# A change to a kernel

A Trainium2 kernel in raw Bass. Each change is traced through the code before it is run; then its result is given, and at the end why.

## The inputs

From the reference program:

~~~python
kernel_name = 'mk_decoder_postln_d1_seqx_r8_f72ed7'
~~~

The reference program's inputs, by name, type and shape:

~~~text
x: float32 [16, 64, 128]
ctx_1024: float32 [16, 64, 128]
L0_attn_W1: float32 [128, 384]
L0_attn_b1: float32 [384]
L0_attn_W2: float32 [128, 128]
L0_attn_b2: float32 [128]
L0_xattn_wq: float32 [128, 128]
L0_xattn_bq: float32 [128]
L0_xattn_wk: float32 [128, 128]
L0_xattn_bk: float32 [128]
L0_xattn_wv: float32 [128, 128]
L0_xattn_bv: float32 [128]
L0_xattn_wo: float32 [128, 128]
L0_xattn_bo: float32 [128]
L0_ffn_norm1_w: float32 [128]
L0_ffn_Wq: float32 [128, 128]
L0_ffn_Wk: float32 [128, 32]
L0_ffn_Wv: float32 [128, 32]
L0_ffn_Wo: float32 [128, 128]
L0_ffn_norm2_w: float32 [128]
L0_ffn_router_w: float32 [128, 8]
L0_ffn_router_b: float32 [8]
L0_ffn_W1: float32 [8, 128, 512]
L0_ffn_b1: float32 [8, 512]
L0_ffn_W2: float32 [8, 128, 512]
L0_ffn_b2: float32 [8, 512]
L0_ffn_W3: float32 [8, 512, 128]
L0_ffn_b3: float32 [8, 128]
~~~

## The kernel

This version passes the check below. Parts that the changes do not touch are left out, as marked.

~~~python
from contextlib import ExitStack
import numpy as np
import concourse.bass as bass
from concourse import mybir
F32 = mybir.dt.float32
BF16 = mybir.dt.bfloat16
I32 = mybir.dt.int32
ALU = mybir.AluOpType
ACT = mybir.ActivationFunctionType
AX = mybir.AxisListType
P = 128
D = 128
S = 64
B = 16
NT = B * S // P
HD = 8
NP = 8
NQ = 4
FF = 512
NE = 8
SCALE = float(HD) ** -0.5
STAGES = 3
STEPS = STAGES * NT
RT_EXP = 12
LN_EPS = 1e-5
RMS_EPS = 1e-6
UP = 2 * FF + 2 * 4
NG = 26
NJ = 24
C_ID = 0
C_I2 = C_ID + P
C_MASK = C_I2 + S
C_COS = C_MASK + 512
C_SIN = C_COS + D
C_MA = C_SIN + D
C_M8 = C_MA + 2
C_IOTA = C_M8 + NQ
C_TRI = C_IOTA + P
C_J = C_TRI + P
C_K = C_J + NG
C_LT = C_K + NE
C_P = C_LT + NE * NE
C_T = C_P + 1
C_ORD = C_T + 2 * NT
C_END = C_ORD + NE
def decoder_kernel(nc, t_in, consts, out):
    ctx = ExitStack()
    with ctx:
        def sb(name, shape, dt=F32):
            return ctx.enter_context(nc.sbuf_tensor(name, shape, dt))
        def sem(name):
            return ctx.enter_context(nc.semaphore(name))
        bank = [ctx.enter_context(nc.psum_tensor(f"bank{i}", [P, 512], F32)) for i in range(8)]
        ps_score = [bank[0], bank[1]]
        ps_pt = [bank[2], bank[3]]
        ps_xt, ps_qkv, ps_o, ps_y = bank[4], bank[5], bank[6], bank[7]
        ps_v = ps_xt[:, 2 * P:3 * P]
        cst = sb("cst", [P, C_END])
        ident = cst[:, C_ID:C_ID + P]
        fold2 = cst[:, C_I2:C_I2 + S]
        mask_a = cst[:, C_MA:C_MA + 2]
        mask_p = cst[:, C_M8:C_M8 + NQ]
        same_q = sb("same_q", [P, P], BF16)
        mask_bf = sb("mask_bf", [P, 512], BF16)
        ones_bf = sb("ones_bf", [3, P], BF16)
        early = sb("early", [P, 4, NT, D])
        x_tok, c_tok, res_b = early[:, 0], early[:, 1], early[:, 2:4]
# ... lines 68 to 81 left out
        bias_row = sb("bias_row", [P, 2, D])
        w_norm = sb("w_norm", [P, 2, D])
        rope_c = sb("rope_c", [P, D])
        rope_s = sb("rope_s", [P, D])
        xt = sb("xt", [P, 2, 2, P])
        q2 = sb("q2", [P, 3, 2, 2, S])
        kt = sb("kt", [P, 2, P])
        k2 = sb("k2", [P, 3, 2, NQ, S])
        vbd = sb("vbd", [P, 4, 2, 4, 80])
        ones_d = sb("ones_d", [P, 2, 32])
        s_sb = sb("s_sb", [P, 2, 512])
        p_sb = sb("p_sb", [P, 2, 512])
        pt_sb = sb("pt_sb", [P, 2, 512])
        smax = sb("smax", [P, 2, NP])
        rsum = sb("rsum", [P, 2, P])
        ot_sb = sb("ot_sb", [P, 2, P])
        stats = sb("stats", [P, 2, 6])
        mv = sb("mv", [P, 2, 2])
        rstd = sb("rstd", [P, 2, 5])
        half_neg = sb("half_neg", [P, 1])
        silu_first = sb("silu_first", [P, 1])
        all_in = sb("all_in", [P, 1])
        rope_a = sb("rope_a", [P, D])
        rope_b = sb("rope_b", [P, D])
# ... lines 106 to 146 left out
        xgt = sb("xgt", [P, 2, P])
        silu, ht = s_sb, pt_sb
        eo = sb("eo", [P, NJ, D])
        yg = sb("yg", [P, 2 * NT, D])
        acc = xr
        fstats = sb("fstats", [P, NT, 6])
        fmv = sb("fmv", [P, NT, 2])
        frstd = sb("frstd", [P, NT, 2])
        base = x2
        y_out = x1
        in_cst = sem("in_cst")
        in_x = sem("in_x")
        in_ctx = sem("in_ctx")
        in_w = sem("in_w")
        in_wx = sem("in_wx")
        in_b = sem("in_b")
        in_w3rd = sem("in_w3rd")
        in_moe = sem("in_moe")
        in_brow = sem("in_brow")
        out_done = sem("out_done")
        c_base = sem("c_base")
        c_bf = sem("c_bf")
        c_wq = sem("c_wq")
        c_wkv = sem("c_wkv")
        c_zero = sem("c_zero")
        c_bqa = sem("c_bqa")
        c_rope = sem("c_rope")
        c_resb = sem("c_resb")
        c_bparts = sem("c_bparts")
        c_half = sem("c_half")
        c_hot = sem("c_hot")
        pe_wx = sem("pe_wx")
        pe_xt = sem("pe_xt")
        pe_qkv = sem("pe_qkv")
        pe_s = sem("pe_s")
        pe_pt = sem("pe_pt")
        pe_o = sem("pe_o")
        pe_vb = sem("pe_vb")
        d_vb = sem("d_vb")
        pe_y = sem("pe_y")
        a_wx = sem("a_wx")
        a_xt = sem("a_xt")
        a_q = sem("a_q")
        a_k = sem("a_k")
        a_pt = sem("a_pt")
        a_sq = sem("a_sq")
        d_mx = sem("d_mx")
        d_s = sem("d_s")
        a_v = sem("a_v")
        d_rs = sem("d_rs")
        d_o = sem("d_o")
        d_res = sem("d_res")
        d_st = sem("d_st")
        d_mv = sem("d_mv")
        a_x = sem("a_x")
        d_ra = sem("d_ra")
# ... lines 203 to 240 left out
        xm_d = nc.dram_tensor("xm_scratch", (NT * P, D), F32, kind="Internal").ap()
        y_d = nc.dram_tensor("y_scratch", (NJ * P, D), F32, kind="Internal").ap()
        block = ctx.enter_context(nc.Block())
        def rstd_sum(n):
            return mv[:, n % 2, 0:1]
        def cnt_rs(n):
            return n + 1 if n < NT else (NT + 2 * (n - NT + 1) if n < 2 * NT else 3 * NT + (n - 2 * NT + 1))
        @block.sync
        def _(sp):
            tiles = "(t c) s e -> (c s) t e"
            sp.dma_start(x_tok[:, :, :], t_in["x"].rearrange(tiles, c=2)).then_inc(in_x, 16)
            sp.dma_start(w_raw[:, :], t_in["L0_attn_W1"]).then_inc(in_w, 16)
            sp.dma_start(w_o[:, 0, :], t_in["L0_attn_W2"]).then_inc(in_w, 16)
            b1 = t_in["L0_attn_b1"].rearrange("(h c d) -> c h d", c=3, d=HD)
            for c in range(3):
                sp.dma_start(bias_col[:, 0, c:c + 1], b1[c].rearrange("h (d u) -> h d u", u=1)).then_inc(in_b, 16)
            for c, n in enumerate(("bq", "bk", "bv")):
                sp.dma_start(bias_col[:, 1, c:c + 1],
                             t_in["L0_xattn_" + n].rearrange("(d u) -> d u", u=1)).then_inc(in_b, 16)
            for r, n in ((bias_row[:, 0, :], "L0_attn_b2"), (bias_row[:, 1, :], "L0_xattn_bo"),
                         (w_norm[:, 0, :], "L0_ffn_norm1_w"), (w_norm[:, 1, :], "L0_ffn_norm2_w")):
                sp.dma_start(r, t_in[n].rearrange("(a e) -> a e", a=1).to_broadcast([P, D])).then_inc(in_w3rd, 16)
            sp.dma_start(w_q[:, 2, :], t_in["L0_ffn_Wq"]).then_inc(in_w3rd, 16)
            sp.dma_start(w_o[:, 2, :], t_in["L0_ffn_Wo"]).then_inc(in_w3rd, 16)
            sp.dma_start(wkv_raw[:, 0, :], t_in["L0_ffn_Wk"]).then_inc(in_w3rd, 16)
            sp.dma_start(wkv_raw[:, 1, :], t_in["L0_ffn_Wv"]).then_inc(in_w3rd, 16)
            sp.dma_start(b_raw[:, :], t_in["L0_ffn_b3"]).then_inc(in_w3rd, 16)
            sp.dma_start(c_tok[:, :, :], t_in["ctx_1024"].rearrange(tiles, c=2)).then_inc(in_ctx, 16)
            sp.dma_start(w_up[:, :, 0:FF], t_in["L0_ffn_W1"].rearrange("e d f -> d e f")).then_inc(in_moe, 16)
            sp.dma_start(w_up[:, :, FF:2 * FF], t_in["L0_ffn_W2"].rearrange("e d f -> d e f")).then_inc(in_moe, 16)
            for k, n in enumerate(("b1", "b2")):
                sp.dma_start(bt_raw[:, k, :], t_in["L0_ffn_" + n].rearrange("e (c f) -> (e c) f", f=P)).then_inc(in_moe, 16)
            for e in range(NE):
                sp.dma_start(w3[:, e, :, :],
                             t_in["L0_ffn_W3"][e].rearrange("(c f) d -> f c d", f=P)).then_inc(in_moe, 16)
            sp.dma_start(rw[:, :], t_in["L0_ffn_router_w"]).then_inc(in_moe, 16)
            sp.dma_start(rb[:, :], t_in["L0_ffn_router_b"].rearrange("(a e) -> a e", a=1)
                         .to_broadcast([P, NE])).then_inc(in_moe, 16)
            sp.wait_ge(c_bparts, 5)
            for k, part in enumerate((b_hi, b_mid, b_lo)):
                sp.dma_start(b_row[k:k + 1, :, :], part[:, :]).then_inc(in_brow, 16)
            sp.wait_ge(c_zero, 9)
            sp.dma_start(y_d.rearrange("(a q) e -> q a e", q=P), eo[:, :, :]).then_inc(y_zero, 16)
            for t in range(NT):
                sp.wait_ge(d_xm, t + 1)
                sp.dma_start(xm_d[t * P:(t + 1) * P, :], xm[:, t, :]).then_inc(xm_out, 16)
            sp.wait_ge(y_zero, 16)
            sp.wait_ge(d_ex, 1)
            last = sp.value_load(last_i[0:1, 0:1], min_val=NT - 1, max_val=NJ // 2 - 1)
            with sp.Fori(0, last + 1) as i:
                sp.wait_ge(d_eo, 2 * i + 2)
                sp.dma_start(y_d.rearrange("(a q) e -> q a e", q=P)[:, bass.ds(i * 2, 2), :],
                             eo[:, bass.ds(i * 2, 2), :]).then_inc(y_out_s, 16)
            for t in range(NT):
                sp.wait_ge(d_fin, t + 1)
                sp.dma_start(out.rearrange(tiles, c=2)[:, t, :], y_out[:, t, :]).then_inc(out_done, 16)
            sp.wait_ge(out_done, 16 * NT)
        MOE_LOADS = 16 * (2 + 2 + NE + 2)
        @block.gpsimd
        def _(pool):
            g = nc.gpsimd
            g.memset(half_neg[:, :], -0.5).then_inc(c_half, 1)
            pool.wait_ge(in_cst, 16)
            pool.wait_ge(in_b, 96)
            pool.wait_ge(c_zero, 8)
            for s in range(3):
                for a in range(2):
                    g.tensor_tensor(bias_qa[:, s, a:a + 1], bias_col[:, s, 0:1], mask_a[:, a:a + 1],
                                    ALU.mult).then_inc(c_bqa, 1)
            def first_residual():
                pool.wait_ge(in_x, 16)
                pool.wait_ge(d_vb, 2)
                g.tensor_tensor(res_b[:, 0, :, :], x_tok[:, :, :],
                                bias_row[:, 0:1, :].to_broadcast([P, NT, D]), ALU.add).then_inc(c_resb, 1)
            def late_setup(i):
                if i < 2:
                    r, c = ((rope_c, C_COS), (rope_s, C_SIN))[i]
                    g.tensor_tensor(r[:, :], cst[:, c:c + D], w_norm[:, 0, :], ALU.mult).then_inc(c_rope, 1)
                elif i < 4:
                    g.tensor_copy((w_k, w_v)[i - 2][:, 2, :].rearrange("e (g r d) -> e g r d", r=4, d=HD),
                                  wkv_raw[:, i - 2, :].rearrange("e (g u d) -> e g u d", u=1, d=HD)
                                  .to_broadcast([P, 4, 4, HD])).then_inc(c_wkv, 1)
                else:
                    if i > 4:
# ... lines 325 to 330 left out
            def expand_keys(n):
                pool.wait_ge(a_k, n + 1)
                if n >= 3:
                    pool.wait_ge(pe_s, 2 * (n - 2))
                g.tensor_tensor(
                    k2[:, n % 3, :, :, :],
                    kt[:, n % 2, :].rearrange("c (b u k) -> c b u k", b=2, u=1).to_broadcast([P, 2, NQ, S]),
                    mask_p.rearrange("c (v p u) -> c v p u", v=1, u=1).to_broadcast([P, 2, NQ, S]),
                    ALU.mult).then_inc(g_k2, 1)
            links = [0]
            def link():
                links[0] += 1
                pool.wait_ge(g_rq, links[0])
            def row_scale(n):
                s, i = n // NT, n % 2
                r = rstd[:, i, :]
                if s < 2:
                    pool.wait_ge(d_mv, n + 1)
                    if n >= 2:
                        pool.wait_ge(a_x, n - 1)
                        if n - 2 >= NT:
                            pool.wait_ge(d_ra, 2 * (n - 2 - NT + 1))
                    g.tensor_scalar(r[:, 0:1], mv[:, i, 1:2], LN_EPS, None, ALU.add).then_inc(g_rq, 1)
                    link()
                    g.tensor_tensor(r[:, 1:2], r[:, 0:1], half_neg[:, :], ALU.pow).then_inc(g_rq, 1)
                    link()
                    g.tensor_scalar(r[:, 4:5], mv[:, i, 0:1], r[:, 1:2], -1.0, ALU.mult, ALU.mult).then_inc(g_rs, 1)
                    if s == 1:
                        pool.wait_ge(g_rs, cnt_rs(n) - 1)
                        g.tensor_tensor(r[:, 2:3], r[:, 1:2], r[:, 1:2], ALU.mult).then_inc(g_rq, 1)
                        link()
                        g.tensor_tensor(r[:, 2:3], r[:, 2:3], mv[:, i, 1:2], ALU.mult).then_inc(g_rq, 1)
                        link()
                        g.tensor_scalar(r[:, 2:3], r[:, 2:3], RMS_EPS, None, ALU.add).then_inc(g_rq, 1)
                        link()
                        g.tensor_tensor(r[:, 3:4], r[:, 2:3], half_neg[:, :], ALU.pow).then_inc(g_rs, 1)
                else:
                    pool.wait_ge(a_sq, n - 2 * NT + 1)
                    pool.wait_ge(d_ra, 2 * NT)
                    if n - 2 >= 2 * NT:
                        pool.wait_ge(d_xm, n - 2 - 2 * NT + 1)
                    g.tensor_scalar(r[:, 0:1], rstd_sum(n), 1.0 / D, RMS_EPS, ALU.mult, ALU.add).then_inc(g_rq, 1)
                    link()
                    g.tensor_tensor(r[:, 1:2], r[:, 0:1], half_neg[:, :], ALU.pow).then_inc(g_rs, 1)
            def rotate(n):
                t = n - NT
                if 0 <= t < NT:
                    pool.wait_ge(d_ra, 2 * (t + 1))
                    ra = rope_a[:, :].rearrange("q (h e) -> q h e", e=2)
                    rbb = rope_b[:, :].rearrange("q (h e) -> q h e", e=2)
                    half = D // 2
                    g.tensor_tensor(xr[:, t, 0:half], ra[:, :, 0], rbb[:, :, 1], ALU.subtract).then_inc(g_xr, 1)
                    g.tensor_tensor(xr[:, t, half:D], rbb[:, :, 0], ra[:, :, 1], ALU.add).then_inc(g_xr, 1)
            def add_bias(n):
                if n < NT:
                    pool.wait_ge(a_x, n + 1)
                    g.tensor_tensor(res_b[:, 1, n, :], x1[:, n, :], bias_row[:, 1, :], ALU.add).then_inc(c_resb, 1)
            def last_scale(a, b):
                pool.wait_ge(d_fmv, b)
                g.tensor_scalar(frstd[:, a:b, 0], fmv[:, a:b, 1], LN_EPS, None, ALU.add).then_inc(g_feps, 1)
                pool.wait_ge(g_feps, 1 if a == 0 else 2)
                g.tensor_tensor(frstd[:, a:b, 1], frstd[:, a:b, 0], half_neg[:, :].to_broadcast([P, b - a]),
                                ALU.pow).then_inc(g_frs, 1)
# ... lines 394 to 418 left out
            pool.wait_ge(y_out_s, last * 16 + 16)
            g.tensor_tensor(all_in[:, :], half_neg[:, :], half_neg[:, :], ALU.mult).then_inc(g_all, 1)
            pool.wait_ge(g_all, 1)
            for t in range(NT):
# ... lines 423 to 428 left out
        def _(pe):
            mm = nc.tensor.matmul
            def turn(o, i, idn):
                return mm(o, i, idn, start=True, stop=True, is_transpose=True)
            def turn_x(n):
                s, t = n // NT, n % NT
                if s == 0:
                    pe.wait_ge(in_x, 16)
                elif s == 1:
                    pe.wait_ge(a_x, t + 1)
                    pe.wait_ge(in_ctx, 16)
                else:
                    pe.wait_ge(g_xr, 2 * (t + 1))
                if n >= 1:
                    pe.wait_ge(a_xt, n)
                    pe.wait_ge(a_v, 4 * n)
                src = (x_tok, x1, xr)[s]
                m = turn(ps_xt[:, 0:P], src[:, t, :], ident)
                if s == 1:
                    m = turn(ps_xt[:, P:2 * P], c_tok[:, t, :], ident)
                m.then_inc(pe_xt, 1)
            def project(n):
                s, i = n // NT, n % 2
                pe.wait_ge(a_xt, n + 1)
                if n >= 1:
                    pe.wait_ge(a_q, 2 * n)
                    pe.wait_ge(a_k, n)
                    pe.wait_ge(a_v, 4 * n)
                if n == 0:
                    pe.wait_ge(c_wq, 3)
                if n == NT:
                    pe.wait_ge(a_wx, 1)
                if n == 2 * NT:
                    pe.wait_ge(c_wkv, 2)
                kv = xt[:, i, 1 if s == 1 else 0, :]
                mm(ps_qkv[:, 0:P], w_q[:, s, :], xt[:, i, 0, :], start=True, stop=True)
                mm(ps_qkv[:, P:2 * P], w_k[:, s, :], kv, start=True, stop=True)
                mm(ps_v, kv, w_v[:, s, :], start=True, stop=True).then_inc(pe_qkv, 1)
            def scores(n):
                i = n % 3
                pe.wait_ge(a_q, 2 * (n + 1))
                pe.wait_ge(g_k2, n + 1)
                for h in range(2):
                    if n >= 1:
                        pe.wait_ge(d_s, 2 * n - 1 + h)
                    c = slice(h * S, (h + 1) * S)
                    mm(ps_score[h][:, :], same_q[c, :], mask_bf[c, :], start=True, stop=False)
                for b in range(2):
                    for h in range(2):
                        c = slice(h * S, (h + 1) * S)
                        k = mm(ps_score[h][:, b * 256:(b + 1) * 256],
                               q2[c, i, b, :, :].rearrange("c a q -> c (a q)"),
                               k2[c, i, b, :, :].rearrange("c p k -> c (p k)"), start=False, stop=(b == 1))
                        if b == 1:
                            k.then_inc(pe_s, 1)
            def turn_p(n, b):
                m = 2 * n + b
                pe.wait_ge(d_s, m + 1)
                if m >= 2:
                    pe.wait_ge(a_pt, m - 1)
                for j in range(4):
                    k = turn(ps_pt[b][:, j * P:(j + 1) * P], s_sb[:, b, j * P:(j + 1) * P], ident)
                k.then_inc(pe_pt, 1)
            def values(n):
                i = n % 4
                pe.wait_ge(a_pt, 2 * n + 2)
                pe.wait_ge(a_v, 4 * (n + 1))
                if n >= 1:
                    pe.wait_ge(d_o, n)
                for a in range(2):
                    for j in range(4):
                        h, jj = j // 2, j % 2
                        p = pt_sb[:, h, :].rearrange("k (b j a q) -> k b j a q", b=2, j=2, a=2)
                        mm(ps_o[32 * j:32 * j + 32, P:2 * P], ones_d[:, a, :], p[:, :, jj, a, :],
                           start=(a == 0), stop=(a == 1))
                for b in range(2):
                    for a in range(2):
                        for j in range(4):
                            h, jj = j // 2, j % 2
                            c = (2 * b + jj) * P + a * S
                            k = mm(ps_o[32 * j:32 * j + 32, b * S:(b + 1) * S], vbd[:, i, b, j, a * 32:(a + 1) * 32],
                                   pt_sb[:, h, c:c + S], start=(a == 0), stop=(a == 1))
                k.then_inc(pe_o, 1)
            def out_proj(n):
                s, t, i = n // NT, n % NT, n % 2
                if n == 0:
                    pe.wait_ge(d_vb, 2)
                if n >= 1:
                    pe.wait_ge(a_x, min(n, 2 * NT))
                if n >= 2 * NT + 1:
                    pe.wait_ge(d_res, t)
                if s < 2:
                    pe.wait_ge(c_resb, 1 if s == 0 else t + 2)
                    mm(ps_y[:, 0:P], ident, res_b[:, s, t, :], start=True, stop=False)
                pe.wait_ge(d_o, n + 1)
                mm(ps_y[:, 0:P], ot_sb[:, i, :], w_o[:, s, :], start=(s == 2), stop=True).then_inc(pe_y, 1)
            def value_bias():
                pe.wait_ge(in_b, 96)
                pe.wait_ge(in_w, 32)
                for s in range(2):
                    k = mm(ps_y[:, s * P:(s + 1) * P], bias_col[:, s, 2:3].to_broadcast([P, P]), w_o[:, s, :],
                           start=True, stop=True)
                k.then_inc(pe_vb, 1)
            def route_turn(h):
                for t in range(4 * h, 4 * h + 4):
                    pe.wait_ge(d_xm, t + 1)
                    k = turn(ps_pt[h][:, (t % 4) * P:(t % 4 + 1) * P], xm[:, t, :], ident)
                k.then_inc(pe_rt_turn, 1)
            def route_logits(h):
                pe.wait_ge(a_rt_copy, h + 1)
                pe.wait_ge(in_moe, MOE_LOADS)
                for t in range(4 * h, 4 * h + 4):
                    k = mm(ps_qkv[:, t * NE:(t + 1) * NE], xmt[:, t, :], rw[:, :], start=True, stop=True)
                k.then_inc(pe_lg, 1)
            pe.wait_ge(in_cst, 16)
            turn_x(0)
            project(0)
# ... lines 546 to 550 left out
            turn_x(1)
            project(1)
            value_bias()
            pe.wait_ge(c_bf, 2)
            for it in range(STEPS + 2):
                if it < STEPS:
                    scores(it)
                if it + 2 < STEPS:
                    turn_x(it + 2)
                if 1 <= it <= STEPS:
                    turn_p(it - 1, 0)
                    turn_p(it - 1, 1)
                if it + 2 < STEPS:
                    project(it + 2)
                if 1 <= it <= STEPS:
                    values(it - 1)
                if 2 <= it:
                    out_proj(it - 2)
                if it == STEPS:
                    route_turn(0)
            route_turn(1)
# ... lines 572 to 578 left out
            pe.wait_ge(c_hot, 3)
            mm(ps_rank, tri_bf[:, :], sel[:, :, :].rearrange("q t e -> q (t e)"), start=True, stop=False)
            for t in range(NT - 1):
                u = NT - 1 - t
                mm(bank[6][:, (t + 1) * NE:NT * NE], all1_bf[:, :],
                   sel[:, t:t + 1, :].to_broadcast([P, u, NE]), start=False, stop=(t == NT - 2))
            for t in range(NT):
                k = mm(ps_count, all1_bf[:, :], sel[:, t, :], start=(t == 0), stop=(t == NT - 1))
            k.then_inc(pe_rank, 1)
            pe.wait_ge(d_hot, 2)
# ... lines 589 to 595 left out
            def turn_slots():
                for u in range(2):
                    k = turn(ps_xgt[:, u * P:(u + 1) * P], xs[:, u, :], ident)
                k.then_inc(pe_xgt, 1)
            def up(u):
                for dst, o in ((ps_h1, 0), (ps_h2, FF)):
                    for c in range(4):
                        k = mm(dst[u][:, c * P:(c + 1) * P], w_now[:, u, o + c * P:o + (c + 1) * P], xgt[:, u, :],
                               start=True, stop=True)
                    k.then_inc(pe_h, 1)
            def down(u, e, done):
                dst = ps_e[u][:, 0:D]
                mm(dst, ones_bf[:, :], b_row[:, bass.ds(e, 1), :].rearrange("d a f -> d (a f)"),
                   start=True, stop=False)
                for c in range(4):
                    pe.wait_ge(d_hh, done + c + 1)
                    k = mm(dst, ht[:, u, c * P:(c + 1) * P], w3[:, bass.ds(e, 1), c, :].rearrange("d a f -> d (a f)"),
                           start=False, stop=(c == 3))
                k.then_inc(pe_e, 1)
            def experts_of(i):
                w = pe.value_load(quad_i[0:1, bass.ds(i, 1)], min_val=0, max_val=NE ** 4 - 1)
                return tuple(pe.snap((w >> 3 * k) & 7) for k in range(4))
# ... lines 618 to 645 left out
                pe.wait_ge(d_w, 2 * i + 4)
                up(1)
                down(0, ea, 8 * i + 8)
            _, _, _, eb = experts_of(last - 1)
            pe.wait_ge(d_eo, 2 * last)
            down(1, eb, 8 * last + 4)
        @block.scalar
        def _(act):
            A = nc.scalar.activation
            act.dma_start(cst[:, :], consts).then_inc(in_cst, 16)
            for c, n in enumerate(("wq", "wk", "wv", "wo")):
                act.dma_start(wx_raw[:, c, :], t_in["L0_xattn_" + n]).then_inc(in_wx, 16)
            def copy_xt(n):
                act.wait_ge(pe_xt, n + 1)
                if n >= 2:
                    act.wait_ge(pe_qkv, n - 1)
                w = 2 if n // NT == 1 else 1
                A(xt[:, n % 2, 0:w, :].rearrange("c x t -> c (x t)"), ps_xt[:, 0:w * P], ACT.Copy).then_inc(a_xt, 1)
            def copy_qk(n):
                s, i = n // NT, n % 2
                act.wait_ge(pe_qkv, n + 1)
                if n == 0:
# ... lines 668 to 670 left out
                if n >= 3:
                    act.wait_ge(pe_s, 2 * (n - 2))
                A(kt[:, i, :], ps_qkv[:, P:2 * P], ACT.Identity, bias=bias_col[:, s, 1:2]).then_inc(a_k, 1)
                for a in range(2):
                    A(q2[:, n % 3, :, a, :], ps_qkv[:, 0:P].rearrange("c (b q) -> c b q", b=2), ACT.Identity,
                      bias=bias_qa[:, s, a:a + 1], scale=mask_a[:, a:a + 1]).then_inc(a_q, 1)
            def exponent(n, b):
                m = 2 * n + b
                act.wait_ge(pe_pt, m + 1)
                if n >= 1:
                    act.wait_ge(pe_o, n)
                A(pt_sb[:, b, :], ps_pt[b][:, :], ACT.Exp, scale=SCALE).then_inc(a_pt, 1)
            def copy_v(n):
                i = n % 4
                act.wait_ge(pe_qkv, n + 1)
                if n == 0:
                    act.wait_ge(c_zero, 8)
                if n >= 4:
                    act.wait_ge(pe_o, n - 3)
                for b in range(2):
                    for p2 in range(2):
                        k = A(vbd[p2 * S:(p2 + 1) * S, i, b, :, :]
                              .rearrange("k j (a c) -> k j a c", a=2)[:, :, :, p2 * 16:p2 * 16 + HD],
                              ps_v[b * S:(b + 1) * S, :]
                              .rearrange("k (j p a d) -> k j p a d", p=2, a=2, d=HD)[:, :, p2, :, :], ACT.Copy)
                        k.then_inc(a_v, 1)
            def finish(n):
                s, t, i = n // NT, n % NT, n % 2
                act.wait_ge(g_rs, cnt_rs(n) - s)
                A((x1, x2)[s][:, t, :], ps_y[:, 0:P], ACT.Identity, bias=rstd[:, i, 4:5],
                  scale=rstd[:, i, 1:2]).then_inc(a_x, 1)
            def square(n):
                t = n - 2 * NT
                act.wait_ge(d_res, t + 1)
                if t >= 1:
                    act.wait_ge(a_sq, t)
                if t >= 2:
                    act.wait_ge(g_rs, cnt_rs(n - 2))
                A(sq[:, :], h3[:, t, :], ACT.Square, accum_out=mv[:, n % 2, 0:1]).then_inc(a_sq, 1)
            copy_xt(0)
            act.wait_ge(in_cst, 16)
            copy_qk(0)
            copy_v(0)
            act.wait_ge(pe_wx, 1)
            for c, w in enumerate((w_q, w_k, w_v, w_o)):
                k = A(w[:, 1, :], ps_pt[0][:, c * P:(c + 1) * P], ACT.Copy)
            k.then_inc(a_wx, 1)
            copy_xt(1)
            copy_qk(1)
            copy_v(1)
            for it in range(STEPS + 3):
                if it - 3 >= 2 * NT:
                    square(it - 3)
                if it + 2 < STEPS:
                    copy_xt(it + 2)
                if 1 <= it <= STEPS:
                    exponent(it - 1, 0)
                    exponent(it - 1, 1)
                if it + 2 < STEPS:
                    copy_qk(it + 2)
                if 3 <= it < 2 * NT + 3:
                    finish(it - 3)
                if it + 2 < STEPS:
                    copy_v(it + 2)
            for h in range(2):
                act.wait_ge(pe_rt_turn, h + 1)
                A(xmt[:, 4 * h:4 * h + 4, :].rearrange("c t q -> c (t q)"), ps_pt[h][:, :], ACT.Copy).then_inc(a_rt_copy, 1)
            act.wait_ge(d_rt, RT_EXP)
            A(rv[:, 3, :], rv[:, 2, :], ACT.Exp).then_inc(a_rt, 1)
# ... lines 740 to 742 left out
            A(w_up[:, :, 2 * FF:UP].rearrange("f e (k c) -> f k e c", k=2),
              ps_pt[0][:, 0:2 * NE * 4].rearrange("f (k e c) -> f k e c", k=2, c=4), ACT.Copy).then_inc(a_bt, 1)
            ps_h1 = [bank[0], bank[2]]
            def copy_slots(u):
                A(xgt[:, u, :], bank[7][:, u * P:(u + 1) * P], ACT.Copy).then_inc(a_xgt, 1)
            def gate(u):
                for c in range(4):
                    k = A(silu[:, u, c * P:(c + 1) * P], ps_h1[u][:, c * P:(c + 1) * P], ACT.Silu,
                          bias=w_now[:, u, 2 * FF + c:2 * FF + c + 1])
                    k.then_inc(a_silu, 1)
# ... lines 753 to 779 left out
        def _(dve):
            v = nc.vector
            def row_max(n, b):
                m = 2 * n + b
                dve.wait_ge(pe_s, m + 1)
                if m >= 2:
                    dve.wait_ge(d_s, m - 1)
                v.tensor_reduce(smax[:, b, :], ps_score[b][:, :].rearrange("q (p k) -> q p k", k=S),
                                AX.X, ALU.max).then_inc(d_mx, 1)
            def minus_max(n, b):
                m = 2 * n + b
                dve.wait_ge(d_mx, m + 1)
                if m >= 2:
                    dve.wait_ge(pe_pt, m - 1)
                v.tensor_tensor(s_sb[:, b, :].rearrange("q (p k) -> q p k", k=S),
                                ps_score[b][:, :].rearrange("q (p k) -> q p k", k=S),
                                smax[:, b, :].rearrange("q (p u) -> q p u", u=1).to_broadcast([P, NP, S]),
                                ALU.subtract).then_inc(d_s, 1)
            def norm_o(n):
                i = n % 2
                dve.wait_ge(pe_o, n + 1)
                if n >= 2:
                    dve.wait_ge(d_o, n - 1)
                v.reciprocal(rsum[:, i, :], ps_o[:, P:2 * P]).then_inc(d_rs, 1)
                dve.wait_ge(d_rs, n + 1)
                if n >= 2:
                    dve.wait_ge(pe_y, n - 1)
                v.tensor_tensor(ot_sb[:, i, :], ps_o[:, 0:P], rsum[:, i, :], ALU.mult).then_inc(d_o, 1)
            def fold_value_bias():
                dve.wait_ge(pe_vb, 1)
                dve.wait_ge(in_w3rd, 16 * 9)
                for s in range(2):
                    v.tensor_tensor(bias_row[:, s, :], ps_y[:, s * P:(s + 1) * P], bias_row[:, s, :],
                                    ALU.add).then_inc(d_vb, 1)
            def add_res(n):
                s, t, i = n // NT, n % NT, n % 2
                dve.wait_ge(pe_y, n + 1)
                if s < 2:
                    v.bn_stats(stats[:, i, :], ps_y[:, 0:P]).then_inc(d_st, 1)
                    dve.wait_ge(d_st, n + 1)
                    if n >= 2:
                        dve.wait_ge(g_rs, cnt_rs(n - 2))
                    v.bn_aggr(mv[:, i, :], stats[:, i, :]).then_inc(d_mv, 1)
                else:
                    dve.wait_ge(a_x, NT + t + 1)
                    v.tensor_tensor(h3[:, t, :], ps_y[:, 0:P], x2[:, t, :], ALU.add).then_inc(d_res, 1)
            def rope(n):
                t, i = n - NT, n % 2
                if 0 <= t < NT:
                    dve.wait_ge(a_x, n + 1)
                    dve.wait_ge(g_rs, cnt_rs(n))
                    if t == 0:
                        dve.wait_ge(c_rope, 2)
                    if t >= 1:
                        dve.wait_ge(g_xr, 2 * t)
                    for r, w in ((rope_a, rope_c), (rope_b, rope_s)):
                        v.scalar_tensor_tensor(r[:, :], x2[:, t, :], rstd[:, i, 3:4], w[:, :],
                                               ALU.mult, ALU.mult).then_inc(d_ra, 1)
            def pre_norm(n):
                t, i = n - 2 * NT, n % 2
                if t >= 0:
                    dve.wait_ge(g_rs, cnt_rs(n))
                    v.scalar_tensor_tensor(xm[:, t, :], h3[:, t, :], rstd[:, i, 1:2], w_norm[:, 1, :],
                                           ALU.mult, ALU.mult).then_inc(d_xm, 1)
            v.memset(vbd[:, :, :, :, :], 0.0).then_inc(c_zero, 1)
            v.memset(ones_d[:, :, :], 0.0).then_inc(c_zero, 1)
            dve.wait_ge(c_zero, 2)
            for p2 in range(2):
                for a in range(2):
                    c = p2 * 16 + a * HD
                    v.memset(ones_d[p2 * S:(p2 + 1) * S, a, c:c + HD], 1.0).then_inc(c_zero, 1)
            v.memset(ones_bf[:, :], 1.0).then_inc(c_zero, 1)
            v.memset(bias_col[:, 2, :], 0.0).then_inc(c_zero, 1)
            v.memset(eo[:, :, :], 0.0).then_inc(c_zero, 1)
            v.memset(all1_bf[:, :], 1.0).then_inc(c_hot, 1)
            dve.wait_ge(in_cst, 16)
            v.tensor_copy(same_q[:, :].rearrange("r (a q) -> r a q", a=2),
                          fold2.rearrange("r (u q) -> r u q", u=1).to_broadcast([P, 2, S])).then_inc(c_bf, 1)
            v.tensor_copy(mask_bf[:, :], cst[:, C_MASK:C_MASK + 512]).then_inc(c_bf, 1)
            v.tensor_copy(tri_bf[:, :], cst[:, C_TRI:C_TRI + P]).then_inc(c_hot, 1)
            v.tensor_copy(iota_bf[:, :], cst[:, C_IOTA:C_IOTA + P]).then_inc(c_hot, 1)
            dve.wait_ge(in_w, 32)
            wv = w_raw[:, :].rearrange("e (h c d) -> e c h d", c=3, d=HD)
            for c, w in enumerate((w_q, w_k, w_v)):
                v.tensor_copy(w[:, 0, :].rearrange("e (h d) -> e h d", d=HD), wv[:, c]).then_inc(c_wq, 1)
            for it in range(STEPS + 3):
                if 2 <= it < STEPS + 2:
                    norm_o(it - 2)
                if it >= 3:
                    add_res(it - 3)
                if it < STEPS:
                    row_max(it, 0)
                    minus_max(it, 0)
                    row_max(it, 1)
                    minus_max(it, 1)
                if it == 0:
                    fold_value_bias()
                rope(it - 4)
                pre_norm(it - 3)
            chain = [0]
            def link(ins):
                chain[0] += 1
                ins.then_inc(d_rt, 1)
                dve.wait_ge(d_rt, chain[0])
# ... lines 884 to 886 left out
            def bc(ap):
                return ap.rearrange("q (t u) -> q t u", u=1).to_broadcast(full)
            dve.wait_ge(in_moe, MOE_LOADS)
            v.tensor_tensor(lg, ps_qkv[:, 0:NT * NE].rearrange("q (t e) -> q t e", e=NE),
                            rb[:, :].rearrange("q (u e) -> q u e", u=1).to_broadcast(full),
                            ALU.add).then_inc(d_lg, 1)
            dve.wait_ge(d_lg, 1)
            order = cst[:, C_ORD:C_ORD + NE].rearrange("q (u e) -> q u e", u=1).to_broadcast(full)
            def pick(src, vmax, one_hot):
                link(v.tensor_reduce(vmax, src, AX.X, ALU.max))
                link(v.tensor_tensor(rt[:, 0, :, :], src, bc(vmax), ALU.is_equal))
                link(v.tensor_tensor(rt[:, 1, :, :], rt[:, 0, :, :], order, ALU.mult))
                link(v.tensor_reduce(rv[:, 7, :], rt[:, 1, :, :], AX.X, ALU.max))
                link(v.tensor_tensor(one_hot, rt[:, 1, :, :], bc(rv[:, 7, :]), ALU.is_equal))
            pick(lg, rv[:, 0, :], rt[:, 2, :, :])
            link(v.scalar_tensor_tensor(rt[:, 3, :, :], rt[:, 2, :, :], -3.0e38, lg, ALU.mult, ALU.add))
            pick(rt[:, 3, :, :], rv[:, 1, :], rt[:, 4, :, :])
            link(v.tensor_tensor(rv[:, 2, :], rv[:, 1, :], rv[:, 0, :], ALU.subtract))
# ... lines 905 to 908 left out
            def rows(c, n):
                return cst[:, c:c + n].rearrange("q (u e) -> q u e", u=1)
# ... lines 911 to 931 left out
            link(v.tensor_tensor(hi_hot[:, :, :], rows(C_J, NG).to_broadcast(hot),
                                 part_f[:, 1, :].rearrange("q (c u) -> q c u", u=1).to_broadcast(hot), ALU.is_equal))
            v.tensor_scalar(hi_p[:, :, :], hi_hot[:, :, :], cst[:, C_P:C_P + 1], None, ALU.mult).then_inc(d_hot, 1)
            v.tensor_tensor(hi_t[:, :, :], hi_hot[:, :, :],
                            cst[:, C_T:C_T + 2 * NT].rearrange("q (c u) -> q c u", u=1).to_broadcast(hot),
                            ALU.mult).then_inc(d_hot, 1)
            dve.wait_ge(c_hot, 3)
            for c in range(2 * NT):
# ... lines 940 to 955 left out
            link(v.scalar_tensor_tensor(last_i[:, 1:2], first[0:1, NE - 1:NE], -1.0, n_tiles[0:1, NE - 1:NE],
                                        ALU.add, ALU.add))
            v.tensor_scalar(last_i[:, 0:1], last_i[:, 1:2], 1, None, ALU.logical_shift_right).then_inc(d_ex, 1)
            dve.wait_ge(a_rt, 1)
            link(v.tensor_scalar(rv[:, 4, :], rv[:, 3, :], 1.0, None, ALU.add))
# ... lines 961 to 963 left out
            def take_slots(j):
                v.tensor_scalar(xs[:, :, :], xg[:, bass.ds(j, 2), :], 0.0, None, ALU.add).then_inc(d_xs, 1)
            def load_up(u, e):
                v.tensor_copy(w_now[:, u, :], w_up[:, bass.ds(e, 1), :].rearrange("d a f -> d (a f)")).then_inc(d_w, 1)
            def pair_of(i):
                w = dve.value_load(pair_i[0:1, bass.ds(i, 1)], min_val=0, max_val=NE ** 2 - 1)
                return dve.snap(w & 7), dve.snap((w >> 3) & 7)
            def hidden(u, done):
                for c in range(4):
                    dve.wait_ge(a_silu, done + c + 1)
                    v.scalar_tensor_tensor(ht[:, u, c * P:(c + 1) * P], ps_h2[u][:, c * P:(c + 1) * P],
                                           w_now[:, u, 2 * FF + 4 + c:2 * FF + 5 + c], silu[:, u, c * P:(c + 1) * P],
                                           ALU.add, ALU.mult).then_inc(d_hh, 1)
            def keep_out(u, j):
                v.tensor_scalar(eo[:, bass.ds(j, 1), :].rearrange("q a e -> q (a e)"), ps_e[u][:, 0:D],
                                0.0, None, ALU.add).then_inc(d_eo, 1)
            dve.wait_ge(in_moe, MOE_LOADS)
            dve.wait_ge(a_bt, 1)
# ... lines 982 to 1024 left out
            def step(ins):
                fin[0] += 1
                ins.then_inc(d_st, 1)
                dve.wait_ge(d_st, fin[0])
            def normalise(t):
                dve.wait_ge(g_frs, 1 if t < NT - 1 else 2)
                v.tensor_scalar(y_out[:, t, :], acc[:, t, :], fmv[:, t, 0:1], frstd[:, t, 1:2],
                                ALU.subtract, ALU.mult).then_inc(d_fin, 1)
            dve.wait_ge(c_base, NT)
            for t in range(NT):
# ... lines 1035 to 1040 left out
                step(v.scalar_tensor_tensor(acc[:, t, :], yg[:, 2 * t + 1, :], rv[:, 6, t:t + 1], acc[:, t, :],
                                            ALU.mult, ALU.add))
                step(v.bn_stats(fstats[:, t, :], acc[:, t, :]))
                v.bn_aggr(fmv[:, t, :], fstats[:, t, :]).then_inc(d_fmv, 1)
            for n in range(NT // 2, NT):
                normalise(n)
def _consts():
    c = np.zeros((P, C_END), np.float32)
    r = np.arange(P)
    c[:, C_ID:C_ID + P] = np.eye(P)
    c[r, C_I2 + r % S] = 1
    q, k = r[:, None] % S, np.arange(512)[None, :] % S
    c[:, C_MASK:C_MASK + 512] = np.where(k <= q, 0.0, -1e30)
    half = P // 2
    theta = (np.float32(1.0) / np.float32(10000.0) ** (np.arange(half, dtype=np.float32) / np.float32(half)))
    ang = (r % S).astype(np.float32)[:, None] * theta[None, :].astype(np.float32)
    c[:, C_COS:C_COS + P] = np.repeat(np.cos(ang), 2, axis=1)
    c[:, C_SIN:C_SIN + P] = np.repeat(np.sin(ang), 2, axis=1)
    c[r, C_MA + (r // HD) % 2] = 1
    c[r, C_M8 + (r // (2 * HD)) % NQ] = 1
    c[:, C_IOTA:C_IOTA + P] = r
    c[:, C_TRI:C_TRI + P] = r[:, None] < r[None, :]
    c[:, C_J:C_J + NG] = np.arange(NG)
    c[:, C_K:C_K + NE] = P * np.arange(NE)
    e = np.arange(NE)
    c[:, C_LT:C_LT + NE * NE] = (e[None, :] < e[:, None]).ravel()
    c[:, C_P] = r
    c[:, C_T:C_T + 2 * NT] = P * (np.arange(2 * NT) % NT)
    c[:, C_ORD:C_ORD + NE] = NE - e
    return c
def kernel(**inputs):
    import concourse.bacc as bacc
    from concourse.bass_utils import run_bass_kernel_spmd
    nc = bacc.Bacc("TRN2", target_bir_lowering=False, num_devices=1)
    arrays, t_in = {}, {}
    for name, a in inputs.items():
        a = np.ascontiguousarray(a)
        arrays["in_" + name] = a
        t_in[name] = nc.dram_tensor("in_" + name, a.shape, mybir.dt.from_np(a.dtype), kind="ExternalInput").ap()
    arrays["in_consts"] = _consts()
    consts = nc.dram_tensor("in_consts", (P, C_END), F32, kind="ExternalInput").ap()
    out = nc.dram_tensor("out", (B, S, D), F32, kind="ExternalOutput").ap()
    decoder_kernel(nc, t_in, consts, out)
    r = run_bass_kernel_spmd(nc, [arrays], core_ids=[0])
    return r.results[0]["out"]
~~~

## The check

Each version is built for the chip and then run in the instruction-level simulator with its race detector on. The run must end, and the outputs must be finite and agree with the reference within bounds. A version can fail by a data race, a semaphore race, a deadlock, NaN or inf, wrong values, a read of memory that it has not written, or a refusal by the build. The simulator fills memory that was never written with NaN and refuses most reads of bytes that still belong to an earlier tile.

## Change 1, to the kernel above

~~~diff
--- before.py
+++ after.py
@@ -42,7 +42,8 @@
 C_P = C_LT + NE * NE
 C_T = C_P + 1
 C_ORD = C_T + 2 * NT
-C_END = C_ORD + NE
+C_E = C_ORD + NE
+C_END = C_E + 4 * 32
 def decoder_kernel(nc, t_in, consts, out):
     ctx = ExitStack()
     with ctx:
@@ -88,12 +89,12 @@
         kt = sb("kt", [P, 2, P])
         k2 = sb("k2", [P, 3, 2, NQ, S])
         vbd = sb("vbd", [P, 4, 2, 4, 80])
-        ones_d = sb("ones_d", [P, 2, 32])
+        ones_d = sb("ones_d", [P, 8 * 34])
         s_sb = sb("s_sb", [P, 2, 512])
         p_sb = sb("p_sb", [P, 2, 512])
         pt_sb = sb("pt_sb", [P, 2, 512])
         smax = sb("smax", [P, 2, NP])
-        rsum = sb("rsum", [P, 2, P])
+        rsum = sb("rsum", [P, 2, 32])
         ot_sb = sb("ot_sb", [P, 2, P])
         stats = sb("stats", [P, 2, 6])
         mv = sb("mv", [P, 2, 2])
@@ -155,6 +156,7 @@
         base = x2
         y_out = x1
         in_cst = sem("in_cst")
+        in_spread = sem("in_spread")
         in_x = sem("in_x")
         in_ctx = sem("in_ctx")
         in_w = sem("in_w")
@@ -181,6 +183,7 @@
         pe_s = sem("pe_s")
         pe_pt = sem("pe_pt")
         pe_o = sem("pe_o")
+        pe_rb = sem("pe_rb")
         pe_vb = sem("pe_vb")
         d_vb = sem("d_vb")
         pe_y = sem("pe_y")
@@ -190,6 +193,7 @@
         a_k = sem("a_k")
         a_pt = sem("a_pt")
         a_sq = sem("a_sq")
+        a_o = sem("a_o")
         d_mx = sem("d_mx")
         d_s = sem("d_s")
         a_v = sem("a_v")
@@ -279,7 +283,7 @@
             sp.wait_ge(c_bparts, 5)
             for k, part in enumerate((b_hi, b_mid, b_lo)):
                 sp.dma_start(b_row[k:k + 1, :, :], part[:, :]).then_inc(in_brow, 16)
-            sp.wait_ge(c_zero, 9)
+            sp.wait_ge(c_zero, 7)
             sp.dma_start(y_d.rearrange("(a q) e -> q a e", q=P), eo[:, :, :]).then_inc(y_zero, 16)
             for t in range(NT):
                 sp.wait_ge(d_xm, t + 1)
@@ -302,7 +306,7 @@
             g.memset(half_neg[:, :], -0.5).then_inc(c_half, 1)
             pool.wait_ge(in_cst, 16)
             pool.wait_ge(in_b, 96)
-            pool.wait_ge(c_zero, 8)
+            pool.wait_ge(c_zero, 6)
             for s in range(3):
                 for a in range(2):
                     g.tensor_tensor(bias_qa[:, s, a:a + 1], bias_col[:, s, 0:1], mask_a[:, a:a + 1],
@@ -496,11 +500,13 @@
                 if n >= 1:
                     pe.wait_ge(d_o, n)
                 for a in range(2):
-                    for j in range(4):
-                        h, jj = j // 2, j % 2
-                        p = pt_sb[:, h, :].rearrange("k (b j a q) -> k b j a q", b=2, j=2, a=2)
-                        mm(ps_o[32 * j:32 * j + 32, P:2 * P], ones_d[:, a, :], p[:, :, jj, a, :],
-                           start=(a == 0), stop=(a == 1))
+                    for c in range(4):
+                        w = (4 * a + c) * 32
+                        for j in range(4):
+                            h, jj = j // 2, j % 2
+                            p = (2 * (c // 2) + jj) * P + a * S + (c % 2) * 32
+                            mm(ps_o[32 * j:32 * j + 32, P:P + 32], ones_d[:, w:w + 32], pt_sb[:, h, p:p + 32],
+                               start=(a == 0 and c == 0), stop=(a == 1 and c == 3))
                 for b in range(2):
                     for a in range(2):
                         for j in range(4):
@@ -509,6 +515,16 @@
                             k = mm(ps_o[32 * j:32 * j + 32, b * S:(b + 1) * S], vbd[:, i, b, j, a * 32:(a + 1) * 32],
                                    pt_sb[:, h, c:c + S], start=(a == 0), stop=(a == 1))
                 k.then_inc(pe_o, 1)
+            def spread(n):
+                if n == 0:
+                    pe.wait_ge(in_spread, 16)
+                pe.wait_ge(d_rs, n + 1)
+                for c in range(4):
+                    for j in range(4):
+                        q = slice(32 * j, 32 * j + 32)
+                        k = mm(ps_o[q, 2 * P + 32 * c:2 * P + 32 * c + 32], cst[q, C_E + 32 * c:C_E + 32 * c + 32],
+                               rsum[q, n % 2, :], start=True, stop=True)
+                k.then_inc(pe_rb, 1)
             def out_proj(n):
                 s, t, i = n // NT, n % NT, n % 2
                 if n == 0:
@@ -557,6 +573,8 @@
                     scores(it)
                 if it + 2 < STEPS:
                     turn_x(it + 2)
+                if 2 <= it:
+                    spread(it - 2)
                 if 1 <= it <= STEPS:
                     turn_p(it - 1, 0)
                     turn_p(it - 1, 1)
@@ -652,9 +670,10 @@
         @block.scalar
         def _(act):
             A = nc.scalar.activation
-            act.dma_start(cst[:, :], consts).then_inc(in_cst, 16)
+            act.dma_start(cst[:, 0:C_E], consts[:, 0:C_E]).then_inc(in_cst, 16)
             for c, n in enumerate(("wq", "wk", "wv", "wo")):
                 act.dma_start(wx_raw[:, c, :], t_in["L0_xattn_" + n]).then_inc(in_wx, 16)
+            act.dma_start(cst[:, C_E:C_END], consts[:, C_E:C_END]).then_inc(in_spread, 16)
             def copy_xt(n):
                 act.wait_ge(pe_xt, n + 1)
                 if n >= 2:
@@ -684,7 +703,7 @@
                 i = n % 4
                 act.wait_ge(pe_qkv, n + 1)
                 if n == 0:
-                    act.wait_ge(c_zero, 8)
+                    act.wait_ge(c_zero, 6)
                 if n >= 4:
                     act.wait_ge(pe_o, n - 3)
                 for b in range(2):
@@ -694,6 +713,11 @@
                               ps_v[b * S:(b + 1) * S, :]
                               .rearrange("k (j p a d) -> k j p a d", p=2, a=2, d=HD)[:, :, p2, :, :], ACT.Copy)
                         k.then_inc(a_v, 1)
+            def copy_o(n):
+                act.wait_ge(pe_o, n + 1)
+                if n >= 2:
+                    act.wait_ge(pe_y, n - 1)
+                A(ot_sb[:, n % 2, :], ps_o[:, 0:P], ACT.Copy).then_inc(a_o, 1)
             def finish(n):
                 s, t, i = n // NT, n % NT, n % 2
                 act.wait_ge(g_rs, cnt_rs(n) - s)
@@ -721,6 +745,8 @@
             for it in range(STEPS + 3):
                 if it - 3 >= 2 * NT:
                     square(it - 3)
+                if 2 <= it < STEPS + 2:
+                    copy_o(it - 2)
                 if it + 2 < STEPS:
                     copy_xt(it + 2)
                 if 1 <= it <= STEPS:
@@ -795,16 +821,17 @@
                                 ps_score[b][:, :].rearrange("q (p k) -> q p k", k=S),
                                 smax[:, b, :].rearrange("q (p u) -> q p u", u=1).to_broadcast([P, NP, S]),
                                 ALU.subtract).then_inc(d_s, 1)
-            def norm_o(n):
+            def recip_o(n):
                 i = n % 2
                 dve.wait_ge(pe_o, n + 1)
                 if n >= 2:
-                    dve.wait_ge(d_o, n - 1)
-                v.reciprocal(rsum[:, i, :], ps_o[:, P:2 * P]).then_inc(d_rs, 1)
-                dve.wait_ge(d_rs, n + 1)
-                if n >= 2:
-                    dve.wait_ge(pe_y, n - 1)
-                v.tensor_tensor(ot_sb[:, i, :], ps_o[:, 0:P], rsum[:, i, :], ALU.mult).then_inc(d_o, 1)
+                    dve.wait_ge(pe_rb, n - 1)
+                v.reciprocal(rsum[:, i, :], ps_o[:, P:P + 32]).then_inc(d_rs, 1)
+            def norm_o(n):
+                i = n % 2
+                dve.wait_ge(pe_rb, n + 1)
+                dve.wait_ge(a_o, n + 1)
+                v.tensor_tensor(ot_sb[:, i, :], ot_sb[:, i, :], ps_o[:, 2 * P:3 * P], ALU.mult).then_inc(d_o, 1)
             def fold_value_bias():
                 dve.wait_ge(pe_vb, 1)
                 dve.wait_ge(in_w3rd, 16 * 9)
@@ -842,12 +869,11 @@
                     v.scalar_tensor_tensor(xm[:, t, :], h3[:, t, :], rstd[:, i, 1:2], w_norm[:, 1, :],
                                            ALU.mult, ALU.mult).then_inc(d_xm, 1)
             v.memset(vbd[:, :, :, :, :], 0.0).then_inc(c_zero, 1)
-            v.memset(ones_d[:, :, :], 0.0).then_inc(c_zero, 1)
+            v.memset(ones_d[:, :], 0.0).then_inc(c_zero, 1)
             dve.wait_ge(c_zero, 2)
             for p2 in range(2):
-                for a in range(2):
-                    c = p2 * 16 + a * HD
-                    v.memset(ones_d[p2 * S:(p2 + 1) * S, a, c:c + HD], 1.0).then_inc(c_zero, 1)
+                v.memset(ones_d[p2 * S:(p2 + 1) * S, :].rearrange("k (m c) -> k m c", c=34)
+                         [:, :, p2 * 16:p2 * 16 + 2], 1.0).then_inc(c_zero, 1)
             v.memset(ones_bf[:, :], 1.0).then_inc(c_zero, 1)
             v.memset(bias_col[:, 2, :], 0.0).then_inc(c_zero, 1)
             v.memset(eo[:, :, :], 0.0).then_inc(c_zero, 1)
@@ -864,12 +890,15 @@
                 v.tensor_copy(w[:, 0, :].rearrange("e (h d) -> e h d", d=HD), wv[:, c]).then_inc(c_wq, 1)
             for it in range(STEPS + 3):
                 if 2 <= it < STEPS + 2:
-                    norm_o(it - 2)
+                    recip_o(it - 2)
                 if it >= 3:
                     add_res(it - 3)
                 if it < STEPS:
                     row_max(it, 0)
                     minus_max(it, 0)
+                if 2 <= it < STEPS + 2:
+                    norm_o(it - 2)
+                if it < STEPS:
                     row_max(it, 1)
                     minus_max(it, 1)
                 if it == 0:
@@ -1067,6 +1096,10 @@
     c[:, C_P] = r
     c[:, C_T:C_T + 2 * NT] = P * (np.arange(2 * NT) % NT)
     c[:, C_ORD:C_ORD + NE] = NE - e
+    j = np.arange(32)
+    for chunk in range(4):
+        c[:, C_E + 32 * chunk:C_E + 32 * chunk + 32] = ((r[:, None] % 32 // HD == j[None, :] // HD)
+                                                       & (r[:, None] % HD == 2 * chunk))
     return c
 def kernel(**inputs):
     import concourse.bacc as bacc
~~~

### Trace

1. Hunks in order.
- `C_E` and `C_END` add 128 constant columns to `cst`.
- `ones_d` becomes [P, 272]; `rsum` becomes [P, 2, 32].
- New semaphores `in_spread`, `pe_rb`, `a_o`.
- `c_zero` waits: SP 9→7, POOL 8→6, ACT 8→6.
- `values` writes its sums to `ps_o[.., P:P+32]` (bank 6) with 32 matmuls.
- New `spread` on PE writes `ps_o[q, 2P:3P]` from `cst` and `rsum`; it is called after `turn_x`.
- The `cst` load is split; the tail increments `in_spread`.
- New `copy_o` on ACT copies `ps_o[:, 0:P]` to `ot_sb`.
- `norm_o` splits into `recip_o` and a new `norm_o`; the waits `d_o n-1`, `d_rs n+1` and `pe_y n-1` leave DVE.
- The `ones_d` memsets of 1.0 drop from four to two; the DVE loop is reordered; `_consts` fills `C_E`.

2. `c_zero` counts. New order: `vbd` 1, `ones_d` zero 2, two ones memsets 3 and 4, `ones_bf` 5, `bias_col[:, 2]` 6, `eo` 7. SP needs `eo` and waits 7. POOL needs `bias_col[:, 2]` and waits 6. ACT needs `vbd` and waits 6. PE reaches `ones_d` in `values(0)` after `a_v >= 4`, which follows ACT's wait for 6. All three counts match the shorter chain.

3. Sum matmuls. Ones sit at column 34m + 16·p2 + {0,1}. The window starts at 32m with m = 4a + c, so inside it the ones are at 2m + 16·p2 + {0,1} = 16·p2 + 8a + 2c + {0,1}. Does block m−1 leak into window m? Its highest column is 34(m−1)+17 = 34m−17, which is at least 32m only for m ≥ 9, and m ≤ 7. Block m+1 starts at 34m+34, beyond 32m+31. The last window is 224:256, inside 272. The moving offset for c=3, jj=1, a=1 is 384+64+32 = 480, ending at 512. Chunk c is b = c//2, half c%2, the same token order as output column b·64+q. `start` is set once per quadrant j, at a=0, c=0, and the group ends before the value matmuls open theirs. The Trainium skill, "PSUM — Partial Sum Buffer", states that such a first matmul clears written-bits and not data, so the finished sums survive.

4. `spread` values. Each 8-row group has rows 2c and 2c+1 filled for c = 0..3, so all 32 rows hold positive sums and the reciprocal is finite. The selector is 1 where `r%32//8 == j//8` and `r%8 == 2*chunk`. Output row m of chunk c therefore receives `rsum` row 8·(m//8)+2c, the reciprocal for that head and those 32 tokens. The arithmetic equals the old normalisation.

5. Operand legality. Both `spread` operands are SBUF at partitions 32j, K = M = N = 32, and the output starts at PSUM partition 32j, so the tile position is (32j, 32j). The four j use different row tiles of one bank, but each writes its own quadrant; the measured TensorE collision is for one bank × quadrant. For one j, the four c share a row tile and are in queue order. The new `norm_o` has one PSUM input, which is allowed. `in_spread` carries one DMA and `spread(0)` waits 16 before the first `cst[q, C_E..]` read.

6. Buffer reuse.
- `rsum[n%2]`: `recip_o(n)` waits `pe_rb >= n-1`, so `spread(n-2)` has read it. `spread(n)` waits `d_rs >= n+1`.
- `ot_sb[n%2]`: `copy_o(n)` waits `pe_y >= n-1`; `out_proj(n-2)` itself waited `d_o >= n-1`. This replaces both removed DVE waits. `norm_o(n)` waits `a_o >= n+1`.
- `ps_o[:, 2P:3P]`: `spread(n)` follows `values(n)` on PE, which waited `d_o >= n`, so `norm_o(n-1)` has read it.
- `values(n+1)` waits `d_o >= n+1`, which implies `a_o`, `pe_rb` and `d_rs` at n+1. Each overwritten byte range is covered.

7. Can the new order deadlock? Trip it=2: PE runs `scores(2)` (needs `d_s` 3, 4 from DVE trip 1), `turn_x(4)`, `spread(0)` (needs `d_rs >= 1`). DVE `recip_o(0)` needs `pe_o >= 1` from PE trip 1. `row_max(2,0)` needs `pe_s >= 5`, given. `minus_max(2,0)` needs `pe_pt >= 3`, from `turn_p(1,0)` after `spread(0)`, which needs only `d_s >= 3` and `a_pt >= 1`. `norm_o(0)` needs `pe_rb >= 1` and `a_o >= 1`; `copy_o(0)` needs only `pe_o >= 1`. `values(1)` then gets `d_o >= 1`. Trip 12: `add_res(9)` needs `pe_y >= 10` from PE trip 11, and `copy_o(10)` needs `pe_y >= 9` from trip 10. Last trip: PE runs it = 0..25, so `spread(23)` is issued; `copy_o(23)`, `recip_o(23)` and `norm_o(23)` run at it=25. All counts reach 24 and no cycle forms. The omitted lines of `copy_qk` and `late_setup` are not used in this argument.

8. Bank 6 now has three engines in one window. Three of the accesses for tile n:
- DVE: `dve.wait_ge(pe_o, n + 1)` then `v.reciprocal(rsum[:, i, :], ps_o[:, P:P + 32])`.
- ACT: `act.wait_ge(pe_o, n + 1)` then `A(ot_sb[:, n % 2, :], ps_o[:, 0:P], ACT.Copy)`.
- PE: `pe.wait_ge(d_rs, n + 1)` then matmuls into `ps_o[q, 2P+32c ..]`.

Is the ACT read ordered against the PE write? `spread` waits on `in_spread` and `d_rs` only. Before it in trip 2, PE waits `a_q >= 6`, `g_k2 >= 3`, `d_s`, `a_xt >= 4` and `a_v >= 16`. ACT produces those by `copy_v(3)` in its trip 1, before `copy_o(0)`. `d_rs >= 1` comes from `recip_o(0)`, which has no `a_o` wait before it. In the other direction, `copy_o(0)` waits `pe_o >= 1`, and for n ≥ 2 `pe_y >= n-1`, never `pe_rb`. So `spread(0)` and `copy_o(0)` are unordered. For n=10, `turn_x(14)`'s analogue waits `a_xt >= 12` and `a_v >= 48`, again ACT's previous trip.

9. Correction to step 8: `spread(10)` runs in trip 12 after `turn_x(14)`, whose waits are `a_xt >= 14` and `a_v >= 56`. These come from `copy_xt(13)` and `copy_v(13)` in ACT trip 11, still before `copy_o(10)` in trip 12. The gap remains.

10. Do disjoint columns excuse it? The ACT read covers columns 0:128, the DVE read 128:160, and the PE write 256:384, all on 128 partitions and hence on all four quadrants. The Trainium skill, "PSUM — Partial Sum Buffer", states that any two of the three engines on one bank × quadrant collide, reads against reads included and at disjoint columns, and that guarding must be by bank. `recip_o(n)` and `copy_o(n)` are released by the same `pe_o` increment, so that pair is also unordered. Both pairs are bank conflicts from n=0.

11. Weighing. Counts, values, legality and progress close in steps 2 to 7. The open fault is bank 6: `copy_o(0)` is ordered with neither `recip_o(0)` nor `spread(0)`. The missing edge is absent on every schedule and recurs on every tile. The bytes are disjoint, so a byte-level check alone would leave the values right, but a PSUM bank conflict counts as a race. The forecast is a data race at the first tile.

Verdict before the run: it fails with a data race (chance of passing: 17 in 100).

### Result

The version failed with a data race.

~~~text
PsumBankConflict: PSUM bank conflict (core 0): Activation READ(bank6) and the earlier DVE READ(bank6) both use PSUM bank 6, partitions 0-31, and nothing orders them: the earlier instruction is DVE instruction #26 and engine Activation is only synchronized with DVE instructions through #19.
Prior Instruction I-4445 : DVE Reciprocal wait:S[pe_o]>=1 out=[dt.float32@rsum_set:[[64, 128], [1, 32]]] in=[dt.float32@bank6_set+128:[[512, 128], [1, 32]]]  update:S[d_rs]++1
Current Instruction I-3752 : ACT Activation wait:S[pe_o]>=1 out=[dt.float32@ot_sb_set:[[256, 128], [1, 128]]] in=[dt.float32@bank6_set:[[512, 128], [1, 128]], 0, 1, 0] func=ActivationFunctionType.Copy  update:S[a_o]++1
~~~

## Trying a fix

Steps 8 and 10 found it: `bank6` is read by DVE #26, `recip_o(0)`, and by `copy_o(0)`; both wait only `pe_o` >= 1, while ACT knows DVE through #19. ACT must wait for `d_rs`, and step 8's twin, `spread` against `copy_o`, needs PE to wait for `a_o`.

~~~diff
--- before.py
+++ after.py
@@ -520,4 +520,5 @@
                     pe.wait_ge(in_spread, 16)
                 pe.wait_ge(d_rs, n + 1)
+                pe.wait_ge(a_o, n + 1)
                 for c in range(4):
                     for j in range(4):
@@ -716,4 +717,5 @@
             def copy_o(n):
                 act.wait_ge(pe_o, n + 1)
+                act.wait_ge(d_rs, n + 1)
                 if n >= 2:
                     act.wait_ge(pe_y, n - 1)
~~~

Bank 6 becomes one chain: `values`, `recip_o`, `copy_o`, `spread`, `norm_o`, then the next `values` through `d_o`. The counts are all n + 1. The new risk is a cycle, but `recip_o(n)` needs only earlier ACT trips, and `square(n-1)` before `copy_o(n)` needs `add_res(n-1)`, whose `pe_y` comes from the previous PE trip. The unseen POOL order, and a fault hidden by the early stop, remain the doubts. Chance of passing: 85 in 100.

The patched version passed the check.

The pass confirms that the edges serve the checker without deadlock; it was not run on a chip. The patch cures both bank-6 orderings and keeps the change. It gives up any overlap of `copy_o` with `recip_o` or `spread`. The older `pe_o` wait in `copy_o` and the older `d_rs` wait in `spread` are now implied. Making `recip_o` wait for `a_o` instead would deadlock from tile 17: `copy_o(n)` follows `square(n-1)`, whose `d_res` comes from `add_res(n-1)`, and that follows `recip_o(n)` on DVE. No run tested the `spread` hunk alone.

## Why change 1 failed

The rule comes from the Trainium skill, "PSUM — Partial Sum Buffer": engines are kept apart by bank × quadrant, whatever the columns. In the original kernel DVE made both reads, so no two engines met in that pair, and PE's next writes waited for `d_o`.

A run on a chip would be harmed when the reads overlap: that page reports a collision error and wrong read data for this pairing (not run on a chip).

The trace in hindsight. Step 10 decided it and named the reported pair.

Step 8's "`a_xt >= 12` and `a_v >= 48`" is false: `turn_x(14)` waits 14 and 56, as step 9 corrected.

Step 6's "This replaces both removed DVE waits" is wrong for the `d_o` wait: that wait stood before the reciprocal and guarded the reuse of `rsum`, and the `pe_rb` wait in `recip_o` takes its place.

Step 10's "guarding must be by bank" is stricter than that page, which asks for bank × quadrant; all four quadrants are shared here, so its finding stands.

Step 11's "recurs on every tile", like step 10's "also unordered" for every `n`, is false for the reported pair, which the printed lines leave open on tiles 0 to 16. For tiles 17 to 23, `square(it - 3)` precedes `copy_o` and waits on `d_res` from `add_res`, which follows `recip_o` on DVE.

The second fault, `spread` against `copy_o`, went unreported (not run alone); the patched version orders it through `a_o`. Step 5's row-tile argument stays unsettled for the chip. Steps 7 and 8 leave the omitted `copy_qk` and POOL lines unexamined.

To carry over. When a change gives a second engine a PSUM read or write, list every engine that touches that bank in the same quadrants and look for an order between each pair of accesses, by a semaphore directly or through other instructions. A shared producer increment does not by itself order two reads, even of disjoint columns.
